# A change to a kernel

A Trainium2 kernel in raw Bass. Each change is traced through the code before it is run; then its result is given, and at the end why.

## The inputs

From the reference program:

~~~python
kernel_name = 'mk_adaln_d1_jaxref_r8_967b26'
~~~

The reference program's inputs, by name, type and shape:

~~~text
L0_attn_x: float32 [1, 2048, 128]
L0_attn_w_qkv: float32 [384, 128]
L0_attn_w_gated: float32 [128, 128]
L0_attn_w_proj: float32 [128, 128]
L0_attn_gn_weight: float32 [128]
L0_attn_gn_bias: float32 [128]
L0_ffn_weight_q: int8 [128, 128]
L0_ffn_weight_scale: float32 [128]
L0_ffn_bias: float32 [128]
L0_c: float32 [1, 128]
L0_wmod: float32 [128, 768]
~~~

## The kernel

This version passes the check below. Parts that the changes do not touch are left out, as marked.

~~~python
from contextlib import ExitStack
import numpy as np
import concourse.bass as bass
from concourse import mybir
F32 = mybir.dt.float32
BF16 = mybir.dt.bfloat16
I32 = mybir.dt.int32
ALU = mybir.AluOpType
ACT = mybir.ActivationFunctionType
AX = mybir.AxisListType
P = 128
T = 2048
C = 128
H, D = 16, 8
L = 32
NJ = P // L
NG = H // NJ
TILES = T // P
GT = 2
GROUPS = TILES // GT
# ... lines 21 to 33 stand in the diff
    _n += _w
CONSTS = _n
# ... lines 36 to 67 stand in the diff
def build(nc, x, wqkv, wgate, wproj, gnw, gnb, wq8, wscale, fbias, cvec, wmod, consts, out):
    with ExitStack() as ctx:
        def sb(name, shape, dt=F32):
            return ctx.enter_context(nc.sbuf_tensor(name, shape, dt))
        def sem(name):
            return ctx.enter_context(nc.semaphore(name))
        X = sb("X", [P, TILES, C])
        K = sb("K", [P, CONSTS])
        Wqkv = sb("Wqkv", [C, 3 * C])
        Wg = sb("Wg", [C, C])
# ... lines 78 to 83 left out
        const = {k: K[:, a:b] for k, (a, b) in AT.items()}
# ... lines 85 to 103 left out
        st1 = sb("st1", [P, TILES, 6])
        mv1 = sb("mv1", [P, TILES, 2])
        ve1 = sb("ve1", [P, TILES])
        rs1 = sb("rs1", [P, TILES])
        XN = sb("XN", [P, 2, GT, C])
        HT = sb("HT", [C, GROUPS, GW])
        SG = sb("SG", [C, T])
        T1 = sb("T1", [P, 2, 2 * C])
# ... lines 112 to 125 stand in the diff
        gmv = sb("gmv", [C, 2])
        ghead = sb("ghead", [C, 2])
        nmw = sb("nmw", [C, 1])
        WpW = sb("WpW", [C, C])
        WpB = sb("WpB", [C, C])
        WpN = sb("WpN", [C, C])
        WA = sb("WA", [C, C])
# ... lines 133 to 138 left out
        st2 = sb("st2", [P, TILES, 6])
        mv2 = sb("mv2", [P, TILES, 2])
        ve2 = sb("ve2", [P, TILES])
        rs2 = sb("rs2", [P, TILES])
        nb2 = sb("nb2", [P, TILES])
# ... lines 144 to 146 left out
        am = sb("am", [P, TILES])
        xs = sb("xs", [P, TILES])
        rx = sb("rx", [P, TILES])
        U = sb("U", [P, 2, GT, C])
        rbias = sb("rbias", [P, 2])
        XQ = sb("XQ", [C, 2, GW], BF16)
# ... lines 153 to 155 left out
        pH = bank("pH")
        pQ = [bank("pQ0"), bank("pQ1")]
        pR = bank("pR")
        pK = bank("pK")
        pA = [bank("pA0"), bank("pA1")]
        pY = bank("pY")
        pP = [pA[0], pA[1], pY, pH]
        pU = [pR, pK]
        pF = [pQ[0], pQ[1]]
        pT = [pA[0], pA[1]]
        pL = [pY, pH]
        x_loaded = [sem(f"x_loaded{g}") for g in range(GROUPS)]
        consts_loaded = sem("consts_loaded")
        ident_loaded = sem("ident_loaded")
        mod_loaded = sem("mod_loaded")
        mod_rows_loaded = sem("mod_rows_loaded")
        weights_loaded = sem("weights_loaded")
        out_weights_loaded = sem("out_weights_loaded")
        qg_zeroed, vb_zeroed, vx_zeroed = sem("qg_zeroed"), sem("vb_zeroed"), sem("vx_zeroed")
        silu_ready, silu_rows = sem("silu_ready"), sem("silu_rows")
        mod_psum, mcol_ready, mrow_ready = sem("mod_psum"), sem("mcol_ready"), sem("mrow_ready")
# ... lines 177 to 192 stand in the diff
        gate_ready, prep_step, gated_y = sem("gate_ready"), sem("prep_step"), sem("gated_y")
        wa_ready, wb_ready = sem("wa_ready"), sem("wb_ready")
        proj_psum, x2_ready = sem("proj_psum"), sem("x2_ready")
        xb_ready = sem("xb_ready")
        ln2_stats, ln2_mv, ln2_ve, ln2_rstd = sem("ln2_stats"), sem("ln2_mv"), sem("ln2_ve"), sem("ln2_rstd")
        nb2_ready = sem("nb2_ready")
        z_ready, zc_ready, h2_ready = sem("z_ready"), sem("zc_ready"), sem("h2_ready")
        amax_ready, xs_ready, rx_ready = sem("amax_ready"), sem("xs_ready"), sem("rx_ready")
        u_ready, u_psum, xq_ready = sem("u_ready"), sem("u_psum"), sem("xq_ready")
        ffn_psum, out_ready = sem("ffn_psum"), sem("out_ready")
        out_stored = [sem(f"out_stored{b}") for b in range(4)]
        last_stored = sem("last_stored")
# ... lines 205 to 208 left out
        def _(sp):
            def load_x(g):
                sp.dma_start(X[:, GT * g:GT * g + GT, :], x_tiles[:, GT * g:GT * g + GT, :]).then_inc(x_loaded[g], 16)
            load_x(0)
            sp.dma_start(Cc[:], cvec).then_inc(mod_loaded, 16)
            sp.dma_start(Wmod[:, 0:2 * C], wmod[:, 0:2 * C]).then_inc(mod_loaded, 16)
            sp.dma_start(K[:, 0:P], consts[:, 0:P]).then_inc(ident_loaded, 16)
            sp.dma_start(Wqkv[:], wqkv).then_inc(weights_loaded, 16)
            load_x(1)
            sp.dma_start(K[:, P:CONSTS], consts[:, P:CONSTS]).then_inc(consts_loaded, 16)
            sp.dma_start(Wg[:], wgate).then_inc(weights_loaded, 16)
            load_x(2)
            sp.dma_start(Wmod[:, 2 * C:6 * C], wmod[:, 2 * C:6 * C]).then_inc(mod_rows_loaded, 16)
            for g in range(3, GROUPS):
                load_x(g)
            sp.dma_start(Wp[:], wproj).then_inc(out_weights_loaded, 16)
            sp.dma_start(W8[:], wq8).then_inc(out_weights_loaded, 16)
            sp.dma_start(Gn[:, 0:1], gnw).then_inc(out_weights_loaded, 16)
# ... lines 227 to 243 stand in the diff
            for i in range(GT):
                n = GT * (GROUPS - 1) + i
                sp.wait_ge(out_ready, n + 1)
                sp.dma_start(out_tiles[:, n, :], OUT[:, (GROUPS - 1) % 4, i, :]).then_inc(last_stored, 16)
            for b in range(4):
                sp.wait_ge(out_stored[b], 16 * ((GROUPS - 2 - b) // 4 + 1))
            sp.wait_ge(last_stored, 16 * GT)
        @block.gpsimd
        def _(pool):
            pool.memset(expo[:], -0.5)
            pool.memset(rbias[:, 0:1], ROUND)
            pool.memset(rbias[:, 1:2], -ROUND)
            pool.memset(VX[:], 0.0).then_inc(vx_zeroed, 1)
            def ln1_root(g):
                t = slice(GT * g, GT * g + GT)
                pool.wait_ge(ln1_mv, GT * (g + 1))
# ... lines 260 to 265 stand in the diff
                pool.tensor_tensor(rs2[:, t], ve2[:, t], expo[:], ALU.pow).then_inc(ln2_rstd, 1)
            def add_rotations(g):
                for i in range(GT):
# ... lines 269 to 275 stand in the diff
                pool.wait_ge(y_ready, g + 1)
                pool.wait_ge(g_ready, g + 1)
                t = slice(GW * g, GW * g + GW)
                pool.tensor_tensor(SGY[:, t], Y[:, t], SG[:, t], ALU.mult).then_inc(gated_y, 1)
            def gated_weights():
                pool.wait_ge(gate_ready, 2)
                pool.tensor_tensor(gscale[:], Frow[:, 0, :], gate[:, 1, :], ALU.mult).then_inc(prep_step, 1)
                pool.tensor_tensor(WpG[:], Wp[:], gate[:, 0, :], ALU.mult).then_inc(prep_step, 1)
                pool.tensor_tensor(gbias[:], Frow[:, 1, :], gate[:, 1, :], ALU.mult).then_inc(gates_ready, 1)
                pool.wait_ge(prep_step, 1)
                pool.tensor_tensor(wf[:], wf0[:], gscale[:], ALU.mult).then_inc(prep_step, 1)
            def normed_weights():
                pool.wait_ge(prep_step, 2)
                pool.tensor_scalar(WpW[:], WpG[:], Gn[:, 0:1], None, ALU.mult).then_inc(gates_ready, 1)
                pool.tensor_scalar(WpB[:], WpG[:], Gn[:, 1:2], None, ALU.mult).then_inc(gates_ready, 1)
            def split_weights(k):
                part, rest, after = [(0, wf, wf1), (1, wf1, wf2), (2, wf2, None)][k]
                pool.wait_ge(prep_step, 3 + 2 * k)
                ins = pool.tensor_copy(wpart[:, part, :], rest[:])
                if after is None:
                    ins.then_inc(gates_ready, 1)
                else:
                    ins.then_inc(prep_step, 1)
                    pool.wait_ge(prep_step, 4 + 2 * k)
                    pool.tensor_tensor(after[:], rest[:], wpart[:, part, :], ALU.subtract).then_inc(prep_step, 1)
            pool.memset(QG[:, 0], 0.0)
            ln1_root(0)
            ln1_root(1)
# ... lines 304 to 312 stand in the diff
                    add_rotations(g + 2)
                if g + 4 < GROUPS:
                    ln1_root(g + 4)
                if g == 3:
# ... lines 317 to 323 left out
            for g in range(EARLY, GROUPS):
                gate_y(g)
            def add_bias(g):
                if g >= 6:
                    pool.wait_ge(out_ready, GT * (g - 5))
                pool.tensor_tensor(XB[:, g % 6], X2[:, g % 6], gbias[:, None, :].to_broadcast([P, GT, C]),
                                   ALU.add).then_inc(xb_ready, 1)
            def add_shift(g):
# ... lines 332 to 334 left out
                pool.tensor_tensor(H2[:, g % 3], ZC[:, g % 2], mrow[:, 1:2, :].to_broadcast([P, GT, C]), ALU.add)\
# ... lines 336 to 350 left out
        def _(act):
            act.wait_ge(mod_loaded, 32)
            act.activation(silu_c[:], Cc[:], ACT.Silu).then_inc(silu_ready, 1)
            def norm_in(g):
                act.wait_ge(mcol_ready, 2)
                act.wait_ge(ht_psum, g + 1)
                act.activation(HT[:, g, :], pH[:, 0:GW], ACT.Identity, bias=mcol[:, 0:1], scale=mcol[:, 1:2])\
# ... lines 358 to 364 stand in the diff
                act.activation(SG[:, t:t + 2 * GW], pQ[k][:], ACT.Silu).then_inc(g_ready, 2)
            def spread_k(g):
                act.wait_ge(consts_loaded, 16)
                act.wait_ge(kt_psum, g + 1)
# ... lines 369 to 416 stand in the diff
                act.wait_ge(proj_psum, g + 1)
                if g >= 6:
                    act.wait_ge(xb_ready, g - 5)
                    act.wait_ge(zc_ready, g - 5)
                act.copy(X2[:, g % 6], pP[g % 4][:, 0:GW].rearrange("p (i c) -> p i c", i=GT)).then_inc(x2_ready, 1)
            def normed_x(g):
# ... lines 423 to 425 left out
                for i in range(GT):
                    n = GT * g + i
                    act.activation(Z[:, g % 2, i, :], X2[:, g % 6, i, :], ACT.Identity, bias=nb2[:, n:n + 1],
                                   scale=rs2[:, n:n + 1]).then_inc(z_ready, 1)
            def quantize(g):
# ... lines 431 to 434 left out
                for i in range(GT):
                    n = GT * g + i
                    act.activation(U[:, b, i, :], H2[:, g % 3, i, :], ACT.Identity, bias=rbias[:, 0:1],
                                   scale=rx[:, n:n + 1]).then_inc(u_ready, 1)
# ... lines 439 to 442 left out
            def unbias(g):
# ... lines 444 to 447 left out
                act.activation(XQ[:, b, :], pU[b][:, 0:GW], ACT.Identity, bias=rbias[:, 1:2]).then_inc(xq_ready, 1)
# ... lines 449 to 451 left out
            act.activation(WA[:], WpW[:], ACT.Copy, scale=grs[:]).then_inc(wa_ready, 1)
# ... lines 453 to 475 left out
        def _(dve):
            def ln1(g):
                dve.wait_ge(x_loaded[g], 16)
                for i in range(GT):
                    n = GT * g + i
                    dve.bn_stats(st1[:, n, :], X[:, n, :]).then_inc(ln1_stats, 1)
                for i in range(GT):
                    n = GT * g + i
                    dve.wait_ge(ln1_stats, n + 1)
# ... lines 485 to 555 stand in the diff
            def gates(k):
                raw = mrow[:, ::3, :]
                if k == 0:
                    dve.wait_ge(mrow_ready, 1)
                    dve.scalar_tensor_tensor(gate_abs[:], raw, -1.0, raw, ALU.mult, ALU.max).then_inc(mod_step, 1)
# ... lines 561 to 576 stand in the diff
            dve.tensor_copy(mcol[:, 0:1], pA[0][:, 0:1]).then_inc(mcol_ready, 1)
            dve.tensor_scalar(mcol[:, 1:2], pA[0][:, 1:2], 1.0, None, ALU.add).then_inc(mcol_ready, 1)
            ln1(1)
            dve.wait_ge(silu_ready, 1)
# ... lines 581 to 629 stand in the diff
            dve.wait_ge(gn_step, 1)
            dve.scalar_tensor_tensor(gmv[:, 1:2], gmv[:, 0:1], gmv[:, 0:1], gmv[:, 1:2], ALU.mult, ALU.add)\
                .then_inc(gn_step, 1)
            dve.wait_ge(gn_psum, 1)
            dve.tensor_copy(ghead[:], pR[:, 0:2]).then_inc(gn_step, 1)
            dve.wait_ge(gn_step, 3)
            dve.tensor_scalar(gsq[:], ghead[:, 0:1], ghead[:, 0:1], LN_EPS, ALU.mult, ALU.subtract)\
                .then_inc(gn_step, 1)
            dve.tensor_tensor(nmw[:], ghead[:, 0:1], Gn[:, 0:1], ALU.mult).then_inc(gn_step, 1)
            dve.wait_ge(gn_step, 4)
            dve.scalar_tensor_tensor(gve[:], ghead[:, 1:2], -1.0, gsq[:], ALU.mult, ALU.subtract).then_inc(gn_ve, 1)
            dve.wait_ge(gn_step, 5)
            dve.wait_ge(gates_ready, 3)
            dve.tensor_scalar(WpN[:], WpG[:], nmw[:], None, ALU.mult).then_inc(gn_step, 1)
            dve.wait_ge(gn_step, 6)
            dve.wait_ge(gn_rstd, 1)
            dve.scalar_tensor_tensor(WB[:], WpN[:], grs[:], WpB[:], ALU.mult, ALU.add).then_inc(wb_ready, 1)
            def shift(g):
                t = slice(GT * g, GT * g + GT)
                dve.wait_ge(ln2_rstd, g + 1)
                dve.scalar_tensor_tensor(nb2[:, t], mv2[:, t, 0], -1.0, rs2[:, t], ALU.mult, ALU.mult)\
# ... lines 651 to 659 left out
            def variance(g):
                t = slice(GT * g, GT * g + GT)
                dve.wait_ge(ln2_mv, GT * (g + 1))
                dve.tensor_scalar(ve2[:, t], mv2[:, t, 1], LN_EPS, None, ALU.add).then_inc(ln2_ve, 1)
            def modulate(g):
# ... lines 665 to 667 left out
                dve.tensor_tensor(ZC[:, g % 2], Z[:, g % 2], cb1[:, None, :].to_broadcast([P, GT, C]), ALU.mult)\
                    .then_inc(zc_ready, 1)
            def finish(g, i):
# ... lines 671 to 675 left out
                dve.scalar_tensor_tensor(OUT[:, g % 4, i, :], pF[b][:, P * i:P * i + P], xs[:, n:n + 1],
                                         XB[:, g % 6, i, :], ALU.mult, ALU.add).then_inc(out_ready, 1)
# ... lines 678 to 682 left out
            def scale(g):
# ... lines 684 to 713 left out
            scale(last - 2)
# ... lines 715 to 718 left out
            scale(last - 1)
            inverse(last - 1)
            absmax(last)
            scale(last)
# ... lines 723 to 728 left out
            for i in range(GT):
# ... lines 730 to 733 left out
                dve.scalar_tensor_tensor(OUT[:, last % 4, i, :], pL[i][:, 0:P], xs[:, n:n + 1],
                                         XB[:, last % 6, i, :], ALU.mult, ALU.add).then_inc(out_ready, 1)
        @block.tensor
        def _(pe):
            ident = const["ident"]
            def keep_warm(n):
                for _ in range(n):
                    pe.matmul(pA[1][:, 0:P], warm[:], warm[:], start=True, stop=True)
            pe.wait_ge(warm_zeroed, 1)
            keep_warm(9)
            pe.wait_ge(mod_loaded, 32)
            pe.wait_ge(silu_ready, 1)
            pe.matmul(pA[0][:, 0:1], Wmod[:, 0:C], silu_c[:], start=True, stop=True)
# ... lines 747 to 757 stand in the diff
            def project_qkv(g, i):
                n = GT * g + i
                pe.wait_ge(weights_loaded, 32)
# ... lines 761 to 778 stand in the diff
                pe.matmul(pQ[k][:, GW * half:GW * half + GW], Wg[:], HT[:, g, :], start=True, stop=True)\
# ... lines 780 to 810 stand in the diff
                    pe.wait_ge(a_ready, n - 1)
                for m in range(NJ):
                    t = slice(P * i + L * m, P * i + L * m + L)
                    ins = pe.matmul(pA[n % 2][:, P * m:P * m + P],
                                    KX[:, b, NJ * i + m, :, :].rearrange("p j s -> p (j s)"), QG[:, b, :, t],
                                    start=True, stop=True)
                ins.then_inc(a_psum, 1)
            def times_v(g, i):
                b, n = g % 2, GT * g + i
                pe.wait_ge(a_ready, n + 1)
# ... lines 821 to 836 stand in the diff
            transpose_x(0)
            keep_warm(2)
            for i in range(GT):
                project_qkv(0, i)
            transpose_x(1)
# ... lines 842 to 884 stand in the diff
                b = g % 4
                if g == 2:
                    pe.wait_ge(y_ready, GROUPS)
                if g == 3:
                    pe.wait_ge(ht_ready, GROUPS)
                if g >= 4:
                    pe.wait_ge(x2_ready, g - 3)
                pe.matmul(pP[b][:, 0:GW], ident, X[:, GT * g:GT * g + GT, :].rearrange("p i c -> p (i c)"),
                          start=True, stop=False, skip_group_check=True)
            def project_out(g):
                b = g % 4
                pe.wait_ge(gated_y, g + 1)
                for i in range(GT):
                    t = slice(GW * g + P * i, GW * g + P * i + P)
                    dst = pP[b][:, P * i:P * i + P]
                    pe.matmul(dst, SG[:, t], WB[:], start=False, stop=False, skip_group_check=True)
                    ins = pe.matmul(dst, SGY[:, t], WA[:], start=False, stop=True, skip_group_check=True)
                ins.then_inc(proj_psum, 1)
            def transpose_u(g):
# ... lines 904 to 907 left out
                for i in range(GT):
                    ins = pe.transpose(pU[b][:, P * i:P * i + P], U[:, b, i, :], ident)
                ins.then_inc(u_psum, 1)
            def feed_forward(g):
# ... lines 912 to 915 left out
                for i in range(GT):
                    for w in range(3):
                        ins = pe.matmul(pF[b][:, P * i:P * i + P], XQ[:, b, P * i:P * i + P], wpart[:, w, :],
                                        start=(w == 0), stop=(w == 2))
                ins.then_inc(ffn_psum, 1)
            residual(3)
            late_gate(EARLY)
# ... lines 923 to 925 left out
            pe.matmul(pR[:, 0:2], const["heads"], gmv[:], start=True, stop=True).then_inc(gn_psum, 1)
# ... lines 927 to 950 left out
            def feed_forward_tile(i):
                pe.wait_ge(xq_ready, GROUPS - 1 + i + 1)
                for w in range(3):
                    ins = pe.matmul(pL[i][:, 0:P], XQ[:, (GROUPS - 1) % 2, P * i:P * i + P], wpart[:, w, :],
# ... lines 955 to 961 left out
def kernel(**inputs):
# ... lines 963 to 966 left out
    rows = np.concatenate([order, C + order, 2 * C + np.arange(C)])
# ... lines 968 to 988 left out
~~~

## The check

Each version is built for the chip and then run in the instruction-level simulator with its race detector on. The run must end, and the outputs must be finite and agree with the reference within bounds. A version can fail by a data race, a semaphore race, a deadlock, NaN or inf, wrong values, a read of memory that it has not written, or a refusal by the build. The simulator fills memory that was never written with NaN and refuses most reads of bytes that still belong to an earlier tile.

## Change 1, to the kernel above

~~~diff
--- before.py
+++ after.py
@@ -21,13 +21,12 @@
 GW = GT * P
 NC = GW // L
 EARLY = 4
-SLOTS = NC + 1
+BLOCKS = NJ + 1
 LN_EPS = 1e-5
 Q_EPS = 1e-6
 Q_MAX = 127.0
 ROUND = 12582912.0
-WIDTHS = dict(ident=P, ropec=TILES * 2 * D, ropes=TILES * 2 * D, mask=P, qdec=L, vdec=H, jmask=NJ, kmask=L,
-              decay=SLOTS, heads=P)
+WIDTHS = dict(ident=P, ropec=2 * C, ropes=2 * C, carry=P, mask=L, kmask=L, jmask=NJ, heads=P)
 AT, _n = {}, 0
 for _k, _w in WIDTHS.items():
     AT[_k] = (_n, _n + _w)
@@ -36,32 +35,32 @@
 def constants():
     gamma = 1.0 - 2.0 ** (-5.0 - np.arange(H))
     half = np.arange(0, D, 2, dtype=np.float32)
-    inv_freq = (np.float32(1.0) / np.float32(10000.0) ** (half / np.float32(D))).astype(np.float32)
-    t = np.arange(T, dtype=np.float32)
-    angle = (t[:, None] * inv_freq[None, :]).astype(np.float32).astype(np.float64)
-    scale = ((half + 0.4 * D) / (1.4 * D))[None, :].astype(np.float64) ** ((t - T // 2) / 512.0)[:, None]
-    cos, sin = np.cos(angle), np.sin(angle)
+    freq = (np.float32(1.0) / np.float32(10000.0) ** (half / np.float32(D))).astype(np.float64)
+    step = ((half + 0.4 * D) / (1.4 * D)).astype(np.float64) ** (1.0 / 512.0)
+    growth = gamma[:, None] * step[None, :]
+    p = np.arange(P)
+    def frame(fn, sign):
+        return fn(p[:, None] * freq[None, :])[:, None, :] * growth[None] ** (sign * p[:, None, None])
     def table(first, second):
-        return np.concatenate([first, second], axis=1)
-    ropec = np.stack([table(cos * scale, cos * scale), table(cos / scale, cos / scale)], axis=1)
-    ropes = np.stack([table(-sin * scale, sin * scale), table(-sin / scale, sin / scale)], axis=1)
-    by_tile = lambda a: a.reshape(TILES, P, 2 * D).transpose(1, 0, 2).reshape(P, TILES * 2 * D)
-    p = np.arange(P)
-    pos = np.arange(L)
+        return np.stack([first, second], axis=2).reshape(P, C)
+    cq, sq, ck, sk = frame(np.cos, 1.0), frame(np.sin, 1.0), frame(np.cos, -1.0), frame(np.sin, -1.0)
+    scale = D ** -0.5
+    carry = np.zeros((H, 2, D // 2, H, 2, D // 2))
+    for h in range(H):
+        for i in range(D // 2):
+            cos, sin, by = np.cos(P * freq[i]), np.sin(P * freq[i]), growth[h, i] ** P
+            carry[h, 0, i, h, 0, i] = carry[h, 1, i, h, 1, i] = by * cos
+            carry[h, 1, i, h, 0, i] = by * sin
+            carry[h, 0, i, h, 1, i] = -by * sin
     head_of = p // D
-    j, s = p // L, p % L
-    head = NJ * np.arange(NG)[None, :] + j[:, None]
-    mask = (pos[None, None, :] >= s[:, None, None]) * gamma[head][:, :, None] ** (-float(L)) * D ** -0.5
     c = {
         "ident": np.eye(P),
-        "ropec": by_tile(ropec),
-        "ropes": by_tile(ropes),
-        "mask": mask.reshape(P, P),
-        "qdec": gamma[head_of][:, None] ** pos[None, :],
-        "vdec": gamma[None, :] ** (L - p % L)[:, None],
+        "ropec": np.concatenate([scale * table(cq, cq), table(ck, ck)], axis=1),
+        "ropes": np.concatenate([scale * table(-sq, sq), table(-sk, sk)], axis=1),
+        "carry": carry.reshape(P, P),
+        "mask": np.arange(L)[None, :] >= (p % L)[:, None],
+        "kmask": (head_of % NJ)[:, None] == (np.arange(L) // D)[None, :],
         "jmask": (head_of % NJ)[:, None] == np.arange(NJ)[None, :],
-        "kmask": ((head_of % NJ)[:, None] == (pos // D)[None, :]) * D ** -0.5,
-        "decay": np.where(np.arange(SLOTS)[None, :] == 0, 0.0, gamma[head_of][:, None] ** float(L)),
         "heads": (head_of[:, None] == head_of[None, :]) / -float(D),
     }
     return np.concatenate([np.asarray(c[k], np.float32) for k in WIDTHS], axis=1)
@@ -112,14 +111,13 @@
         T2 = sb("T2", [P, 2, 2 * C])
         QK = sb("QK", [P, 2, GT, 2 * C])
         VD = sb("VD", [P, 2, GT, C])
+        QT = sb("QT", [C, 2, GW])
         QG = sb("QG", [C, 2, NG, GW])
         KX = sb("KX", [C, 2, NC, NJ, L])
-        VX = sb("VX", [P, 2, NC, NG, L])
-        VB = sb("VB", [P, 2, GT, NJ, C])
+        VX = sb("VX", [P, 2, NC * NG, NJ, D])
+        VB = sb("VB", [P, 2, NJ, GT, C])
         AM = sb("AM", [P, 3, NJ * P])
-        KV = sb("KV", [C, 2, L, SLOTS])
-        SC = sb("SC", [C, 2, L, SLOTS])
-        DEC = sb("DEC", [C, L, SLOTS])
+        SC = sb("SC", [C, 4, BLOCKS, L])
         Y = sb("Y", [C, T])
         SGY = sb("SGY", [C, T])
         gst = sb("gst", [C, GROUPS, 6])
@@ -177,16 +175,18 @@
         mod_step = sem("mod_step")
         gates_ready = sem("gates_ready")
         ln1_stats, ln1_mv, ln1_ve, ln1_rstd = sem("ln1_stats"), sem("ln1_mv"), sem("ln1_ve"), sem("ln1_rstd")
+        xn_first = sem("xn_first")
         xn_ready, ht_psum, ht_ready = sem("xn_ready"), sem("ht_psum"), sem("ht_ready")
         qkv_psum = sem("qkv_psum")
         g_psum, g_ready = sem("g_psum"), sem("g_ready")
         rope_parts, qk_ready, vd_ready = sem("rope_parts"), sem("qk_ready"), sem("vd_ready")
-        qt_psum, kt_psum, kx_ready = sem("qt_psum"), sem("kt_psum"), sem("kx_ready")
-        qg_first, qg_ready = sem("qg_first"), sem("qg_ready")
+        kt_psum, kx_ready = sem("kt_psum"), sem("kx_ready")
+        qt_ready, qg_loaded = sem("qt_ready"), [sem("qg_loaded0"), sem("qg_loaded1")]
         warm_zeroed = sem("warm_zeroed")
         vb_loaded = [sem("vb_loaded0"), sem("vb_loaded1")]
-        vx_ready = sem("vx_ready")
-        kv_psum, kv_ready, states_ready = sem("kv_psum"), sem("kv_ready"), sem("states_ready")
+        vj_psum, vx_ready = sem("vj_psum"), sem("vx_ready")
+        states_zeroed = sem("states_zeroed")
+        kv_psum, states_ready = sem("kv_psum"), sem("states_ready")
         a_psum, a_ready, y_partial = sem("a_psum"), sem("a_ready"), sem("y_partial")
         y_psum, y_ready, gn_stats = sem("y_psum"), sem("y_ready"), sem("gn_stats")
         gn_step, gn_psum, gn_ve, gn_rstd = sem("gn_step"), sem("gn_psum"), sem("gn_ve"), sem("gn_rstd")
@@ -227,17 +227,32 @@
             sp.dma_start(Gn[:, 1:2], gnb).then_inc(out_weights_loaded, 16)
             sp.dma_start(Frow[:, 0, :], wscale.partition_broadcast(P)).then_inc(out_weights_loaded, 16)
             sp.dma_start(Frow[:, 1, :], fbias.partition_broadcast(P)).then_inc(out_weights_loaded, 16)
-            def spread_v(g):
+            def prefix_v(g):
                 b = g % 2
                 sp.wait_ge(vd_ready, GT * (g + 1))
                 if g >= 2:
-                    sp.wait_ge(kv_psum, g - 1)
+                    sp.wait_ge(kv_psum, GT * (g - 1))
                 for m in range(NJ):
                     rows = slice(L * m, L * m + L)
-                    sp.dma_start(VB[rows, b, :, m, :], VD[rows, b, :, :]).then_inc(vb_loaded[b], 16)
+                    sp.dma_start(VB[rows, b, m:NJ].rearrange("p k i c -> p k (i c)"),
+                                 VD[rows, b].rearrange("p i c -> p (i c)")[:, None, :].to_broadcast([L, NJ - m, GW]))\
+                        .then_inc(vb_loaded[b], 16)
+            def spread_q(g):
+                b = g % 2
+                sp.wait_ge(qt_ready, g + 1)
+                if g == 0:
+                    sp.wait_ge(qg_zeroed, 1)
+                if g >= 2:
+                    sp.wait_ge(y_psum, g - 1)
+                for q in range(NG):
+                    rows = slice(L * q, L * q + L)
+                    sp.dma_start(QG[rows, b, q, :], QT[rows, b, :]).then_inc(qg_loaded[b], 16)
+            spread_q(0)
             sp.wait_ge(vb_zeroed, 1)
-            for g in range(GROUPS):
-                spread_v(g)
+            prefix_v(0)
+            for g in range(1, GROUPS):
+                spread_q(g)
+                prefix_v(g)
             for g in range(GROUPS - 1):
                 sp.wait_ge(out_ready, GT * (g + 1))
                 sp.dma_start(out_tiles[:, GT * g:GT * g + GT, :], OUT[:, g % 4, :, :]).then_inc(out_stored[g % 4], 16)
@@ -260,6 +275,13 @@
                 pool.tensor_scalar(ve1[:, t], mv1[:, t, 1], LN_EPS, None, ALU.add).then_inc(ln1_ve, 1)
                 pool.wait_ge(ln1_ve, g + 1)
                 pool.tensor_tensor(rs1[:, t], ve1[:, t], expo[:], ALU.pow).then_inc(ln1_rstd, 1)
+            def center(g):
+                pool.wait_ge(ln1_rstd, g + 1)
+                pool.wait_ge(ht_psum, g - 1)
+                for i in range(GT):
+                    n = GT * g + i
+                    pool.tensor_scalar(XN[:, g % 2, i, :], X[:, n, :], mv1[:, n, 0:1], rs1[:, n:n + 1],
+                                       ALU.subtract, ALU.mult).then_inc(xn_ready, 1)
             def ln2_root(g):
                 t = slice(GT * g, GT * g + GT)
                 pool.wait_ge(ln2_ve, g + 1)
@@ -269,7 +291,7 @@
                     n = GT * g + i
                     pool.wait_ge(rope_parts, 2 * (n + 1))
                     if g >= 2:
-                        pool.wait_ge(kv_psum, g - 1)
+                        pool.wait_ge(kv_psum, GT * (g - 1))
                     pool.tensor_tensor(QK[:, g % 2, i, :], T1[:, n % 2, :], T2[:, n % 2, :], ALU.add)\
                         .then_inc(qk_ready, 1)
             def gate_y(g):
@@ -304,9 +326,12 @@
             pool.memset(QG[:, 1], 0.0).then_inc(qg_zeroed, 1)
             add_rotations(0)
             ln1_root(2)
+            center(2)
             add_rotations(1)
             ln1_root(3)
             for g in range(GROUPS):
+                if g + 3 < GROUPS:
+                    center(g + 3)
                 if 1 <= g <= EARLY:
                     gate_y(g - 1)
                 if g + 2 < GROUPS:
@@ -358,7 +383,7 @@
                     .then_inc(ht_ready, 1)
             def gate_in(g):
                 act.wait_ge(g_psum, g + 1)
-                act.activation(SG[:, GW * g:GW * g + GW], pH[:, GW:2 * GW], ACT.Silu).then_inc(g_ready, 1)
+                act.activation(SG[:, GW * g:GW * g + GW], pY[:, GW:2 * GW], ACT.Silu).then_inc(g_ready, 1)
             def late_gates_in(k):
                 act.wait_ge(g_psum, EARLY + 2 * (k + 1))
                 t = GW * (EARLY + 2 * k)
@@ -369,48 +394,50 @@
                 if g >= 2:
                     act.wait_ge(a_psum, GT * (g - 1))
                 for j in range(NJ):
-                    act.activation(KX[:, g % 2, :, j, :], pK[:, 0:GW].rearrange("p (n t) -> p n t", t=L), ACT.Copy,
+                    act.activation(KX[:, g % 2, :, j, :], pK[:, GW:2 * GW].rearrange("p (n t) -> p n t", t=L), ACT.Copy,
                                    scale=const["jmask"][:, j:j + 1])\
                         .then_inc(kx_ready, 1)
-            def spread_v(g, chunks=range(NJ)):
+            def spread_v(g):
                 b = g % 2
-                act.wait_ge(vx_zeroed, 1)
-                act.wait_ge(vd_ready, GT * (g + 1))
-                if g >= 2:
-                    act.wait_ge(y_psum, g - 1)
-                src = VD[:, b].rearrange("p i (q c) -> p i q c", q=NG)
-                for m in chunks:
-                    for j in range(NJ):
-                        act.copy(VX[L * j:L * j + L, b, m::NJ, :, D * j:D * j + D],
-                                 src[L * m:L * m + L, :, :, D * j:D * j + D]).then_inc(vx_ready, 1)
-            def spread_q(g):
-                act.wait_ge(qg_zeroed, 1)
-                act.wait_ge(qt_psum, g + 1)
-                if g >= 2:
-                    act.wait_ge(y_psum, g - 1)
-                for q in range(NG):
-                    rows = slice(L * q, L * q + L)
-                    act.copy(QG[rows, g % 2, q, :], pR[rows, 0:GW]).then_inc(qg_ready, 1)
+                act.wait_ge(vj_psum, g + 1)
+                if g == 0:
+                    act.wait_ge(vx_zeroed, 1)
+                if g >= 2:
+                    act.wait_ge(y_partial, GT * (g - 1))
+                for j in range(NJ):
+                    rows = slice(L * j, L * j + L)
+                    act.copy(VX[rows, b, :, j, :], pH[rows, GW:2 * GW].rearrange("p (k e) -> p k e", e=D))\
+                        .then_inc(vx_ready, 1)
+            def keep_q(g):
+                act.wait_ge(kt_psum, g + 1)
+                if g >= 2:
+                    act.wait_ge(qg_loaded[g % 2], 16 * NG * (g // 2))
+                act.copy(QT[:, g % 2, :], pK[:, 0:GW]).then_inc(qt_ready, 1)
+            def keep_y(g):
+                act.wait_ge(y_psum, g + 1)
+                if g < EARLY:
+                    act.wait_ge(g_psum, g + 1)
+                act.copy(Y[:, GW * g:GW * g + GW], pY[:, 0:GW]).then_inc(y_ready, 1)
             norm_in(0)
             norm_in(1)
-            spread_v(0, range(NJ // 2))
+            spread_v(0)
+            keep_q(0)
             spread_k(0)
-            gate_in(0)
-            spread_v(0, range(NJ // 2, NJ))
-            gate_in(1)
-            spread_q(1)
+            keep_q(1)
             norm_in(2)
             spread_k(1)
             spread_v(1)
-            gate_in(2)
+            keep_y(0)
+            gate_in(0)
             norm_in(3)
             for g in range(1, GROUPS):
                 if g + 1 < GROUPS:
-                    spread_q(g + 1)
+                    keep_q(g + 1)
                     spread_k(g + 1)
                     spread_v(g + 1)
-                if g + 2 < EARLY:
-                    gate_in(g + 2)
+                keep_y(g)
+                if g < EARLY:
+                    gate_in(g)
                 if g + 3 < GROUPS:
                     norm_in(g + 3)
             def keep_x2(g):
@@ -485,71 +512,41 @@
                     dve.bn_aggr(mv1[:, n, :], st1[:, n, :]).then_inc(ln1_mv, 1)
             def ln1_apply(g):
                 dve.wait_ge(ln1_rstd, g + 1)
-                if g >= 2:
-                    dve.wait_ge(ht_psum, g - 1)
                 for i in range(GT):
                     n = GT * g + i
                     dve.tensor_scalar(XN[:, g % 2, i, :], X[:, n, :], mv1[:, n, 0:1], rs1[:, n:n + 1],
-                                      ALU.subtract, ALU.mult).then_inc(xn_ready, 1)
-            ropec = const["ropec"].rearrange("p (n a d) -> p n a d", n=TILES, a=2)
-            ropes = const["ropes"].rearrange("p (n a r i) -> p n a r i", n=TILES, a=2, r=2)
+                                      ALU.subtract, ALU.mult).then_inc(xn_first, 1)
             def rope(g, i):
-                b = g % 2
                 dve.wait_ge(consts_loaded, 16)
                 n = GT * g + i
                 ps = pQ[n % 2]
                 dve.wait_ge(qkv_psum, n + 1)
                 if n >= 2:
                     dve.wait_ge(qk_ready, n - 1)
-                dve.tensor_tensor(T1[:, n % 2, :].rearrange("p (a h d) -> p a h d", a=2, h=H),
-                                  ps[:, 0:2 * C].rearrange("p (a h d) -> p a h d", a=2, h=H),
-                                  ropec[:, n, :, None, :].to_broadcast([P, 2, H, D]), ALU.mult)\
-                    .then_inc(rope_parts, 1)
-                for a in range(2):
-                    src = ps[:, C * a:C * a + C].rearrange("p (h r i) -> p h r i", h=H, r=2)
-                    ins = dve.tensor_tensor(
-                        T2[:, n % 2, C * a:C * a + C].rearrange("p (h r i) -> p h r i", h=H, r=2),
-                        src[:, :, ::-1, :], ropes[:, n, a, None, :, :].to_broadcast([P, H, 2, D // 2]), ALU.mult)
-                ins.then_inc(rope_parts, 1)
-            def decay_v(g, i):
+                dve.tensor_tensor(T1[:, n % 2, :], ps[:, 0:2 * C], const["ropec"], ALU.mult).then_inc(rope_parts, 1)
+                by_half = lambda u: u.rearrange("p (h r i) -> p h r i", r=2, i=D // 2)
+                dve.tensor_tensor(by_half(T2[:, n % 2, :]), by_half(ps[:, 0:2 * C])[:, :, ::-1, :],
+                                  by_half(const["ropes"]), ALU.mult).then_inc(rope_parts, 1)
+            def keep_v(g, i):
                 b, n = g % 2, GT * g + i
-                ps = pQ[n % 2]
                 if i == 0 and g >= 2:
                     dve.wait_ge(vb_loaded[b], 16 * NJ * (g // 2))
-                    dve.wait_ge(vx_ready, NJ * NJ * (g - 1))
-                dve.tensor_tensor(VD[:, b, i, :].rearrange("p (h d) -> p h d", h=H),
-                                  ps[:, 2 * C:3 * C].rearrange("p (h d) -> p h d", h=H),
-                                  const["vdec"][:, :, None].to_broadcast([P, H, D]), ALU.mult)\
-                    .then_inc(vd_ready, 1)
-            def decay_y(g):
-                dve.wait_ge(y_psum, g + 1)
-                dve.tensor_tensor(Y[:, GW * g:GW * g + GW].rearrange("p (n t) -> p n t", t=L),
-                                  pY[:, 0:GW].rearrange("p (n t) -> p n t", t=L),
-                                  const["qdec"][:, None, :].to_broadcast([C, NC, L]), ALU.mult).then_inc(y_ready, 1)
-            def states(g):
-                b = g % 2
-                if g >= 2:
-                    dve.wait_ge(y_psum, g - 1)
-                if g == 0:
-                    dve.memset(KV[:, 0, :, 0:1], 0.0).then_inc(kv_ready, 1)
-                else:
-                    dve.wait_ge(states_ready, g)
-                    dve.tensor_copy(KV[:, b, :, 0], SC[:, 1 - b, :, NC]).then_inc(kv_ready, 1)
-                dve.wait_ge(kv_psum, g + 1)
-                dve.tensor_tensor(KV[:, b, :, 1:SLOTS].rearrange("p e n -> p n e"),
-                                  pR[:, GW:2 * GW].rearrange("p (n e) -> p n e", e=L),
-                                  const["kmask"][:, None, :].to_broadcast([C, NC, L]), ALU.mult).then_inc(kv_ready, 1)
-                dve.wait_ge(kv_ready, 2 * (g + 1))
-                dve.tensor_tensor_scan(SC[:, b].rearrange("p e n -> p (e n)"), DEC[:].rearrange("p e n -> p (e n)"),
-                                       KV[:, b].rearrange("p e n -> p (e n)"), 0.0, ALU.mult, ALU.add)\
+                dve.tensor_copy(VD[:, b, i, :], pQ[n % 2][:, 2 * C:3 * C]).then_inc(vd_ready, 1)
+            def states(n):
+                dve.wait_ge(kv_psum, n + 1)
+                if n >= 4:
+                    dve.wait_ge(y_psum, n // GT - 1)
+                dve.tensor_tensor(SC[:, n % 4], pR[:, 0:BLOCKS * L].rearrange("p (k e) -> p k e", e=L),
+                                  const["kmask"][:, None, :].to_broadcast([C, BLOCKS, L]), ALU.mult)\
                     .then_inc(states_ready, 1)
             def mask_scores(n):
                 dve.wait_ge(a_psum, n + 1)
                 if n >= 3:
                     dve.wait_ge(y_partial, n - 2)
-                dve.tensor_tensor(AM[:, n % 3, :].rearrange("p (m t) -> p m t", m=NJ),
-                                  pA[n % 2][:].rearrange("p (m t) -> p m t", m=NJ),
-                                  const["mask"][:, None, :].to_broadcast([P, NJ, P]), ALU.mult).then_inc(a_ready, 1)
+                dve.tensor_tensor(AM[:, n % 3, :].rearrange("p (m t) -> p m t", t=L),
+                                  pA[n % 2][:].rearrange("p (m t) -> p m t", t=L),
+                                  const["mask"][:, None, :].to_broadcast([P, NJ * NG, L]), ALU.mult)\
+                    .then_inc(a_ready, 1)
             def group_stats(g):
                 dve.wait_ge(y_ready, g + 1)
                 dve.bn_stats(gst[:, g, :], Y[:, GW * g:GW * g + GW]).then_inc(gn_stats, 1)
@@ -561,16 +558,17 @@
                     dve.tensor_scalar(gate_sgn[:], raw, 0.0, 2.0, ALU.is_ge, ALU.mult).then_inc(mod_step, 1)
                 elif k == 1:
                     dve.tensor_scalar(cb1[:], mrow[:, 2, :], 1.0, None, ALU.add)
-                    dve.wait_ge(mod_step, 4)
+                    dve.wait_ge(mod_step, 3)
                     dve.tensor_scalar(gate_big[:], gate_abs[:], 0.25, None, ALU.max).then_inc(mod_step, 1)
                 else:
-                    dve.wait_ge(mod_step, 5)
+                    dve.wait_ge(mod_step, 4)
                     dve.scalar_tensor_tensor(gate[:], gate_sgn[:], -1.0, gate_big[:], ALU.add, ALU.mult)\
                         .then_inc(gate_ready, 1)
                     dve.wait_ge(out_weights_loaded, 16 * 6)
                     dve.tensor_copy(wf0[:], W8[:]).then_inc(gate_ready, 1)
             dve.memset(warm[:], 0.0).then_inc(warm_zeroed, 1)
             dve.memset(VB[:], 0.0).then_inc(vb_zeroed, 1)
+            dve.memset(SC[:, 3, :, :], 0.0).then_inc(states_zeroed, 1)
             ln1(0)
             ln1_apply(0)
             dve.wait_ge(mod_psum, 1)
@@ -581,49 +579,35 @@
             dve.memset(silu_b[:], 1.0).then_inc(mod_step, 1)
             dve.wait_ge(mod_step, 1)
             dve.tensor_scalar(silu_b[:], silu_b[:], silu_c[:], None, ALU.mult).then_inc(silu_rows, 1)
-            dve.wait_ge(consts_loaded, 16)
-            dve.tensor_copy(DEC[:], const["decay"][:, None, :].to_broadcast([C, L, SLOTS])).then_inc(mod_step, 1)
             ln1_apply(1)
             for i in range(GT):
                 rope(0, i)
-            for i in range(GT):
-                decay_v(0, i)
+                keep_v(0, i)
             ln1(2)
-            dve.wait_ge(qt_psum, 1)
-            dve.wait_ge(qg_zeroed, 1)
-            for q in range(NG):
-                rows = slice(L * q, L * q + L)
-                dve.tensor_copy(QG[rows, 0, q, :], pR[rows, 0:GW]).then_inc(qg_first, 1)
             for i in range(GT):
                 rope(1, i)
-                decay_v(1, i)
-            ln1_apply(2)
+                keep_v(1, i)
             ln1(3)
             mask_scores(0)
             dve.wait_ge(mod_psum, 2)
             dve.tensor_copy(mrow[:], pY[:].rearrange("p (a c) -> p a c", a=4)).then_inc(mrow_ready, 1)
-            mask_scores(1)
-            dve.wait_ge(mod_step, 2)
-            states(0)
             for g in range(GROUPS):
                 if g >= 1:
                     mask_scores(GT * g)
                     group_stats(g - 1)
-                    mask_scores(GT * g + 1)
-                if g + 3 < GROUPS:
-                    ln1_apply(g + 3)
+                mask_scores(GT * g + 1)
+                states(GT * g)
                 if g + 2 < GROUPS:
                     rope(g + 2, 0)
-                    decay_v(g + 2, 0)
+                    keep_v(g + 2, 0)
+                states(GT * g + 1)
+                if g + 2 < GROUPS:
                     rope(g + 2, 1)
-                    decay_v(g + 2, 1)
-                if g + 1 < GROUPS:
-                    states(g + 1)
+                    keep_v(g + 2, 1)
                 if g + 4 < GROUPS:
                     ln1(g + 4)
                 if g < 3:
                     gates(g)
-                decay_y(g)
             group_stats(GROUPS - 1)
             dve.wait_ge(gn_stats, GROUPS)
             dve.bn_aggr(gmv[:], gst[:].rearrange("p g s -> p (g s)")).then_inc(gn_step, 1)
@@ -747,11 +731,14 @@
             pe.matmul(pA[0][:, 1:2], Wmod[:, C:2 * C], silu_c[:], start=True, stop=True).then_inc(mod_psum, 1)
             def transpose_x(g):
                 pe.wait_ge(ident_loaded, 16)
-                pe.wait_ge(xn_ready, GT * (g + 1))
+                if g < 2:
+                    pe.wait_ge(xn_first, GT * (g + 1))
+                else:
+                    pe.wait_ge(xn_ready, GT * (g - 1))
                 if g >= 1:
                     pe.wait_ge(ht_ready, g)
                 if g >= 2:
-                    pe.wait_ge(g_ready, min(g, EARLY))
+                    pe.wait_ge(vx_ready, NJ * (g - 1))
                 for i in range(GT):
                     ins = pe.transpose(pH[:, P * i:P * i + P], XN[:, g % 2, i, :], ident)
                 ins.then_inc(ht_psum, 1)
@@ -761,18 +748,23 @@
                 pe.wait_ge(ht_ready, g + 1)
                 if n >= 2:
                     pe.wait_ge(vd_ready, n - 1)
-                pe.matmul(pQ[n % 2][:, 0:3 * C], HT[:, g, P * i:P * i + P], Wqkv[:], start=True, stop=True)\
+                tokens = HT[:, g, P * i:P * i + P]
+                pe.matmul(pQ[n % 2][:, 0:2 * C], tokens, Wqkv[:, 0:2 * C], start=True, stop=True)
+                pe.matmul(pQ[n % 2][:, 2 * C:3 * C], tokens, Wqkv[:, 2 * C:3 * C], start=True, stop=True)\
                     .then_inc(qkv_psum, 1)
-            def q_spread(g):
-                if g == 0:
-                    pe.wait_ge(qg_first, NG)
-                else:
-                    pe.wait_ge(qg_ready, NG * g)
+            def project_heads_v(g):
+                pe.wait_ge(ht_ready, min(g + 2, GROUPS))
+                if g >= 1:
+                    pe.wait_ge(vx_ready, NJ * g)
+                values = Wqkv[:, 2 * C:3 * C].rearrange("c (q j e) -> c j q e", q=NG, j=NJ)
+                for k in range(NC):
+                    for j in range(NJ):
+                        ins = pe.matmul(pH[L * j:L * j + L, GW + L * k:GW + L * k + L], HT[:, g, L * k:L * k + L],
+                                        values[:, j], start=True, stop=True, skip_group_check=True)
+                ins.then_inc(vj_psum, 1)
             def project_gate(g):
-                pe.wait_ge(ht_ready, max(g + 1, 2))
-                if g >= 1:
-                    pe.wait_ge(g_ready, g)
-                pe.matmul(pH[:, GW:2 * GW], Wg[:], HT[:, g, :], start=True, stop=True).then_inc(g_psum, 1)
+                pe.wait_ge(weights_loaded, 32)
+                pe.matmul(pY[:, GW:2 * GW], Wg[:], HT[:, g, :], start=True, stop=True).then_inc(g_psum, 1)
             def late_gate(g):
                 k, half = (g - EARLY) // 2, (g - EARLY) % 2
                 pe.wait_ge(vd_ready, TILES)
@@ -780,31 +772,29 @@
                     .then_inc(g_psum, 1)
             def transpose_qk(g):
                 b = g % 2
-                if g == 1:
-                    pe.wait_ge(qg_first, NG)
-                if g >= 2:
-                    pe.wait_ge(kv_ready, 2 * g)
                 if g >= 1:
+                    pe.wait_ge(qt_ready, g)
                     pe.wait_ge(kx_ready, NJ * g)
                 for i in range(GT):
                     pe.wait_ge(qk_ready, GT * g + i + 1)
-                    ins = pe.transpose(pR[:, P * i:P * i + P], QK[:, b, i, 0:C], ident)
-                ins.then_inc(qt_psum, 1)
-                for i in range(GT):
-                    ins = pe.transpose(pK[:, P * i:P * i + P], QK[:, b, i, C:2 * C], ident)
+                    ins = pe.transpose(pK[:, P * i:P * i + P], QK[:, b, i, 0:C], ident)
+                for i in range(GT):
+                    ins = pe.transpose(pK[:, GW + P * i:GW + P * i + P], QK[:, b, i, C:2 * C], ident)
                 ins.then_inc(kt_psum, 1)
-            def chunk_states(g):
-                b = g % 2
+            def chunk_states(g, i):
+                b, n = g % 2, GT * g + i
                 pe.wait_ge(vb_loaded[b], 16 * NJ * (g // 2 + 1))
-                q_spread(max(g, 1))
-                if g >= 1:
-                    pe.wait_ge(kv_ready, 2 * g)
-                for i in range(GT):
-                    for q in range(NG):
-                        ch = slice(L * q, L * q + L)
-                        ins = pe.matmul(pR[ch, GW + P * i:GW + P * i + P], QK[:, b, i, C + L * q:C + L * q + L],
-                                        VB[:, b, i, :, ch], start=True, stop=True)
-                ins.then_inc(kv_psum, 1)
+                if n == 0:
+                    pe.wait_ge(states_zeroed, 1)
+                else:
+                    pe.wait_ge(states_ready, n)
+                for q in range(NG):
+                    ch = slice(L * q, L * q + L)
+                    pe.matmul(pR[ch, L:BLOCKS * L], QK[:, b, i, C + L * q:C + L * q + L], VB[:, b, :, i, ch],
+                              start=True, stop=False, skip_group_check=True)
+                pe.matmul(pR[:, 0:BLOCKS * L], const["carry"],
+                          SC[:, (n - 1) % 4, NJ:BLOCKS, :].to_broadcast([C, BLOCKS, L]),
+                          start=False, stop=True, skip_group_check=True).then_inc(kv_psum, 1)
             def scores(g, i):
                 b, n = g % 2, GT * g + i
                 if n >= 2:
@@ -821,16 +811,19 @@
                 for m in range(NJ):
                     k = NJ * i + m
                     for q in range(NG):
-                        ins = pe.matmul(pY[L * q:L * q + L, L * k:L * k + L], VX[:, b, k, q, :],
+                        ins = pe.matmul(pY[L * q:L * q + L, L * k:L * k + L],
+                                        VX[:, b, NG * k + q].rearrange("p j e -> p (j e)"),
                                         AM[:, n % 3, P * m + L * q:P * m + L * q + L],
                                         start=(k == 0), stop=False, skip_group_check=True)
                 ins.then_inc(y_partial, 1)
             def times_states(g, i):
                 b = g % 2
-                pe.wait_ge(states_ready, g + 1)
-                for k in range(NJ * i, NJ * i + NJ):
+                n = GT * g + i
+                pe.wait_ge(states_ready, n + 1)
+                for m in range(NJ):
+                    k = NJ * i + m
                     for q in range(NG):
-                        ins = pe.matmul(pY[L * q:L * q + L, L * k:L * k + L], SC[:, b, :, k],
+                        ins = pe.matmul(pY[L * q:L * q + L, L * k:L * k + L], SC[:, n % 4, m, :],
                                         QG[:, b, q, L * k:L * k + L], start=False, stop=True, skip_group_check=True)
                 if i == GT - 1:
                     ins.then_inc(y_psum, 1)
@@ -842,43 +835,41 @@
             pe.wait_ge(mod_rows_loaded, 16)
             pe.wait_ge(silu_rows, 1)
             pe.matmul(pY[:], silu_b[:], Wmod[:, 2 * C:6 * C], start=True, stop=True).then_inc(mod_psum, 1)
+            project_heads_v(0)
             transpose_qk(0)
-            project_qkv(1, 0)
-            project_gate(0)
-            project_qkv(1, 1)
+            for i in range(GT):
+                project_qkv(1, i)
             pe.wait_ge(mcol_ready, 2)
             for g in range(GROUPS):
-                q_spread(g)
+                b = g % 2
+                pe.wait_ge(qg_loaded[b], 16 * NG * (g // 2 + 1))
                 pe.wait_ge(kx_ready, NJ * (g + 1))
                 scores(g, 0)
+                if g + 1 < GROUPS:
+                    transpose_qk(g + 1)
                 if g == 0:
-                    project_gate(1)
-                    transpose_qk(1)
                     transpose_x(2)
-                    scores(g, 1)
-                    chunk_states(0)
+                scores(g, 1)
+                if g + 1 < GROUPS:
+                    project_heads_v(g + 1)
+                chunk_states(g, 0)
+                if g == 0:
                     pe.wait_ge(mrow_ready, 1)
                 else:
-                    if g + 1 < GROUPS:
-                        transpose_qk(g + 1)
-                    scores(g, 1)
                     pe.wait_ge(y_ready, g)
-                pe.wait_ge(vx_ready, NJ * NJ * (g + 1))
+                    pe.wait_ge(g_ready, min(g, EARLY))
+                pe.wait_ge(vx_ready, NJ * (g + 1))
                 times_v(g, 0)
                 if g + 2 < GROUPS:
                     project_qkv(g + 2, 0)
-                else:
-                    times_states(g, 0)
+                chunk_states(g, 1)
                 times_v(g, 1)
                 if g + 2 < GROUPS:
                     project_qkv(g + 2, 1)
-                if g + 1 < GROUPS:
-                    chunk_states(g + 1)
-                if g + 2 < EARLY:
-                    project_gate(g + 2)
-                if g + 2 < GROUPS:
-                    times_states(g, 0)
+                times_states(g, 0)
                 times_states(g, 1)
+                if g < EARLY:
+                    project_gate(g)
                 if g + 3 < GROUPS:
                     transpose_x(g + 3)
             def residual(g):
~~~

### Trace

1. The diff, hunk by hunk.
 - Constants: `SLOTS` goes and `BLOCKS`=5 arrives. The rope tables now cover only the positions within a tile and are shared by all tiles, and `carry`, unscaled `mask` and unscaled `kmask` replace the decay tables.
 - Buffers: `QT` is new, `VX`, `VB` and `SC` are reshaped, `KV` and `DEC` go.
 - Semaphores: `xn_first`, `qt_ready`, `qg_loaded[2]`, `vj_psum` and `states_zeroed` are new.
 - SP: `prefix_v` and `spread_q` DMAs.
 - Pool: `center`; the kv_psum count is now per tile.
 - ACT: `spread_v` reads pH, `keep_q` reads pK, `keep_y` and `gate_in` read pY.
 - DVE: `ln1_apply` only for groups 0 and 1, `rope` uses full tables, `keep_v` is a plain copy, `states(n)` runs per tile, mod_step counts drop by one.
 - PE: head projections into pH, q and k both into pK, `chunk_states` per tile in pR, loop reordered.

2. Space. Per partition `QT` adds 2048 B. `KV` (2304) and `DEC` (1152) go. `SC` moves from 2304 to 2560 B. `VX` and `VB` keep their sizes and the constants shrink. The total falls.

3. Math of the tables. q carries D^-0.5·growth^p and k carries growth^-p, with growth = gamma·step, so a product within a tile decays as growth^(t-s), which is what the old scale, `qdec`, `vdec` and mask factors gave together. The largest k factor is about 0.96875^-127/0.73, near 77, which is harmless in fp32. For the next tile a state needs growth^128 and a rotation by -128f: first' = first·cos + second·sin, second' = second·cos - first·sin. The matmul uses `carry[in, out]`; `carry[h,1,i,h,0,i] = by * sin` and `carry[h,0,i,h,1,i] = -by * sin` agree. `stack(axis=2)` gives (h r i), the order `by_half` expects. Since scale sits in q, dropping it from both `mask` and `kmask` is consistent.

4. Prefix states. `VB[rows, b, m:NJ]` puts chunk m in blocks m..3, and the lower blocks stay zero from the memset. pR columns 32:160 are therefore running sums after chunks 0..3, and columns 0:32 are meant to be carry alone. Are columns 0:32 stale? Each `start=True` matmul writes one 32-partition quadrant. By the Trainium skill's PSUM page, that clears written bits over the whole bank in that quadrant. After the four q trips, the carry matmul with `start=False` overwrites 0:32 and adds on 32:160. Its operand `SC[:, (n-1)%4, 4:5, :]` is [C,1,32] broadcast to [C,5,32] = 160 columns, matching the output. At n=0 the slot is 3, zeroed under `states_zeroed`. `times_states` uses block m, holding only chunks before m.

5. SC and pR reuse. chunk n waits `states_ready, n`, so DVE has left pR and slot (n-1)%4 is written. `states(4)` waits y_psum 1, after group 0 read slot 0; `states(15)` waits y_psum 6, after group 5 read slot 3. `states(3)` over the zeroed slot follows kv_psum 4, hence follows the n=0 carry.

6. Values path. pH row 32j+s, column GW+32k+8q+e comes from `values[:, j]`, four runs of eight. Splitting by e=8 gives index 4k+q, which is `VX[:, b, NG * k + q]`. Rows of j fill only block j, and the rest is zero from the pool memset behind `vx_zeroed`. 32 pieces = NC·NG. Output row 32q+8j+e is head 4q+j. `spread_v(g)` waits y_partial 2(g-1), covering the old reader of the slot.

7. pH conflicts. Could `project_heads_v` write while ACT reads the bank? heads_v(1) waits ht_ready 3, so norm_in(2), the reader of the last transpose issued, has finished; it also waits vx_ready 4. transpose_x(3) waits vx_ready 8 and ht_ready 3. For the last trip, heads_v(7) waits ht_ready 8. residual(3) into pH follows the PE wait vx_ready 32 of g=7. No overlap remains.

8. pY. project_gate(g) has `start=True` in columns 256:512 and clears the bank's bits. Does it break Y's sum? It is issued after `times_states(g, 1)`, when no accumulation is left. `keep_y(g)` also waits g_psum g+1 for g<4, so ACT does not read while that matmul writes. The next times_v waits y_ready g and g_ready min(g,4). For g=0 it waits mrow_ready, so DVE's read of pY is over.

9. pK, QT, QG. transpose_qk(g) waits qt_ready g and kx_ready 4g, so both ACT readers are done. `keep_q(2)` waits qg_loaded[0] 64, the four DMAs of group 0 in full, and further increments cannot precede qt_ready 3. spread_q(2) waits y_psum 1. PE waits 64, 128, up to 256 on each parity. These are full totals, as the Trainium skill's DMA page demands.

10. VB, VD, QK. prefix_v(2) waits kv_psum 2, group 0's two tiles. keep_v(2,0) waits vb_loaded[0] 64. add_rotations(2) waits kv_psum 2. The removed vx_ready wait guarded ACT reads of VD that no longer exist. The DMA destination names each element once; only its source repeats.

11. XN and the pool. `center(2)` waits ht_psum 1 and its own ln1_rstd 3; mv1 and X come through ln1_mv. PE waits xn_ready 2 for group 2, and up to 12 for group 7. Groups 0 and 1 use xn_first 2 and 4.

12. mod_step. memset gives 1, gate_abs and gate_sgn give 2 and 3, then wait 3; gate_big gives 4, then wait 4. Consistent. PE reads `carry` with no wait of its own on consts_loaded, but kx_ready comes from ACT, which waited for it.

13. Deadlock, g=0. PE scores(0,0) needs keep_q(0) and spread_k(0), which need only transpose_qk(0). transpose_qk(1) needs add_rotations(1), behind center(2), which needs ln1(2) and ht_psum 1. heads_v(1) needs norm_in(2), placed after keep_q(1) on ACT; both producers are already issued on PE. chunk(0,1) needs states(0), after mask_scores(1), whose scores are issued. times_states(0,1) needs states(1), after rope(2,0), whose project_qkv(2,0) precedes. transpose_x(3) needs spread_v(1), before keep_y(0) on ACT.

14. Middle trip g=3. heads_v(4) needs norm_in(5), at the end of ACT trip 2, after keep_y(2), whose PE work ended in trip 2. center(6) needs ln1_root(6) of pool trip 2. rope(5,1) needs qk_ready 10, pool trip 2. Last trip g=7: transpose_qk, heads_v and project_qkv are skipped; chunk(7,1) needs states(14), then states(15) follows. No cycle.

15. Forecast. Hidden lines that might name a removed semaphore cannot be judged. The riskiest new access is the carry matmul into pR columns 0:32, closed by the four `start=True` quadrant matmuls before it and by `states_ready, n`. Nothing printed fails, so the version is expected to pass.

Verdict before the run: it passes the check (chance of passing: 86 in 100).

### Result

The version passed the check. It also gave the right result on a Trainium2 chip.

## Why change 1 passed

A near version failed with a data race:

~~~text
PsumBankConflict: PSUM bank conflict (core 0): Activation READ(pK) and the earlier PE WRITE(pK) both use PSUM bank 4, partitions 0-31, and nothing orders them: the earlier instruction is PE instruction #58 and engine Activation is only synchronized with PE instructions through #56.
Prior Instruction I-1273 :  PE Matmult out=[dt.float32@pK_set+384:[[512, 128], [1, 128]]] in=[dt.float32@K_set:[[964, 128], [1, 128]], dt.float32@QK_set+384:[[1024, 128], [1, 128]]] start_tensor_calc=True stop_tensor_calc=True is_transpose=True tile_size=(128, 128) tile_position=(0, 0)  update:S[kt_psum]++1
[cut]
~~~

From that version to this one:

~~~diff
--- before.py
+++ after.py
@@ -181,5 +181,5 @@
         g_psum, g_ready = sem("g_psum"), sem("g_ready")
         rope_parts, qk_ready, vd_ready = sem("rope_parts"), sem("qk_ready"), sem("vd_ready")
-        qt_psum, kt_psum, kx_ready = sem("qt_psum"), sem("kt_psum"), sem("kx_ready")
+        kt_psum, kx_ready = sem("kt_psum"), sem("kx_ready")
         qt_ready, qg_loaded = sem("qt_ready"), [sem("qg_loaded0"), sem("qg_loaded1")]
         warm_zeroed = sem("warm_zeroed")
@@ -410,5 +410,5 @@
                         .then_inc(vx_ready, 1)
             def keep_q(g):
-                act.wait_ge(qt_psum, g + 1)
+                act.wait_ge(kt_psum, g + 1)
                 if g >= 2:
                     act.wait_ge(qg_loaded[g % 2], 16 * NG * (g // 2))
@@ -416,4 +416,6 @@
             def keep_y(g):
                 act.wait_ge(y_psum, g + 1)
+                if g < EARLY:
+                    act.wait_ge(g_psum, g + 1)
                 act.copy(Y[:, GW * g:GW * g + GW], pY[:, 0:GW]).then_inc(y_ready, 1)
             norm_in(0)
@@ -557,8 +559,8 @@
                 elif k == 1:
                     dve.tensor_scalar(cb1[:], mrow[:, 2, :], 1.0, None, ALU.add)
-                    dve.wait_ge(mod_step, 4)
+                    dve.wait_ge(mod_step, 3)
                     dve.tensor_scalar(gate_big[:], gate_abs[:], 0.25, None, ALU.max).then_inc(mod_step, 1)
                 else:
-                    dve.wait_ge(mod_step, 5)
+                    dve.wait_ge(mod_step, 4)
                     dve.scalar_tensor_tensor(gate[:], gate_sgn[:], -1.0, gate_big[:], ALU.add, ALU.mult)\
                         .then_inc(gate_ready, 1)
@@ -752,5 +754,5 @@
                     .then_inc(qkv_psum, 1)
             def project_heads_v(g):
-                pe.wait_ge(ht_ready, max(g + 1, 2))
+                pe.wait_ge(ht_ready, min(g + 2, GROUPS))
                 if g >= 1:
                     pe.wait_ge(vx_ready, NJ * g)
@@ -777,5 +779,4 @@
                     pe.wait_ge(qk_ready, GT * g + i + 1)
                     ins = pe.transpose(pK[:, P * i:P * i + P], QK[:, b, i, 0:C], ident)
-                ins.then_inc(qt_psum, 1)
                 for i in range(GT):
                     ins = pe.transpose(pK[:, GW + P * i:GW + P * i + P], QK[:, b, i, C:2 * C], ident)
~~~

The easiest place to break is pK, which now holds both transposes of a group: q in columns 0:256 and k in columns 256:512, one PSUM bank. `keep_q` reads only the q half, so waiting for the q transposes alone looks sufficient. It is not. The Trainium skill's PSUM page states that two engines may not touch one bank in the same quadrant at once, even at disjoint columns.

The near version had that shape: `ins.then_inc(qt_psum, 1)` followed the q transposes, and `keep_q` waited for `qt_psum, g + 1`. Its message reports an Activation read of pK against a PE write of `pK_set+384`, the second k transpose, which carries `update:S[kt_psum]++1`. Activation was synchronized only through PE #56, and that write is #58. The reading line is cut; it is likely `keep_q`, because `spread_k` already waits on `kt_psum`.

Here `act.wait_ge(kt_psum, g + 1)` in `keep_q` delays the read until the last transpose into the bank has finished. In the other direction `pe.wait_ge(qt_ready, g)` and `pe.wait_ge(kx_ready, NJ * g)` hold the next group's writes until both readers are done. The rule comes from the message and the skill page; the order comes from the code.

The trace in hindsight. The forecast was right. Step 8 checks bank sharing in pY in both directions; step 7 checks pH by the waits that PE makes before it writes. Step 9 checks pK only from the writer's side (`qt_ready`, `kx_ready`) and omits the `kt_psum` wait in `keep_q`, the line the near run tests; step 15 names the carry matmul as the riskiest access instead.

Step 13 is false in "which need only transpose_qk(0)". On ACT, `spread_v(0)` comes before `keep_q(0)` and waits for `vj_psum` 1 and `vx_zeroed`; `spread_k(0)` also waits for `consts_loaded`. All three have earlier producers, so no cycle follows.

The result settles step 15's doubt about hidden lines naming a removed semaphore, and the values of steps 3 and 4 within the check's bounds.

To carry over. When a change puts two products of one engine into one PSUM bank and the same quadrant, check that each reader of that quadrant on another engine waits for the last write issued into it, not just for the columns it reads, and that the next writes wait for every reader.
